# Gated cross-attention with ALiBi and a ternary-weight gated feed-forward layer

A Trainium2 kernel in raw Bass, and a series of changes to it. Each change is traced through the code, then its result is given.

The kernel projects queries, keys and values, splitting float32 operands into high and low parts, then runs masked attention for 16 batches and a feed-forward layer on quantised weights. PE multiplies into the PSUM tensors `bank` and `wide`; ACT takes exponentials and copies results out; DVE takes row maxima, remainders and statistics; Pool quantises weights; SP issues most of the DMAs. Scores of one batch are interleaved on PE with transposed scores and value products of earlier batches through `behind`. Query and key rows sit in rotating slots, filled by `load_qk` and counted in `qk_in`, and several SBUF buffers lie over others whose use has ended. Explicit semaphores such as `s_maxed`, `exp_done`, `nm_ready` and `o_copied` order every hand-over between engines.

## The inputs

The reference program's inputs, by name, type and shape:

~~~text
x: float32 [16, 100, 512]
ctx_2048: float32 [16, 361, 512]
mask_BxS2_bf1: bool [16, 361]
g_xattn: float32 [1]
g_ffn: float32 [1]
L0_xattn_Wq: float32 [512, 512]
L0_xattn_Wk: float32 [512, 128]
L0_xattn_Wv: float32 [512, 128]
L0_xattn_Wo: float32 [512, 512]
L0_ffn_w_gate: float32 [2048, 512]
L0_ffn_w_up: float32 [2048, 512]
L0_ffn_w_down: float32 [512, 2048]
L0_ffn_ln_weight: float32 [2048]
~~~

## The kernel

This version passes the check below. Parts that the changes do not touch are left out, as marked.

~~~python
from contextlib import ExitStack
import concourse.bass as bass
from concourse import mybir
F32 = mybir.dt.float32
F32R = mybir.dt.float32r
BF16 = mybir.dt.bfloat16
U8 = mybir.dt.uint8
U16 = mybir.dt.uint16
ALU = mybir.AluOpType
ACT = mybir.ActivationFunctionType
AX_X = mybir.AxisListType.X
P = 128
B, SQ, D = 16, 100, 512
SK = 361
SKP = SK + 1
CT_BUFS = 3
G, HPG, DH = 4, 4, 32
H = G * HPG
HQ = HPG * SQ
C = D // P
CTW = C * SK + 1
F = 2048
FC = F // P
NJ = F // 512
T = B * SQ
NT, TAIL = T // P, T % P
KT = 121
KT_AT = [0, 120, 240]
KT_USED = [120, 120, 121]
UNITS = len(KT_AT) * G
PAIRS = H // 2
ROWS_S = 3 * DH + 5
ROWS = ROWS_S + 2
XG = 4
WCH = 3 * C
QCH = 1024
QN = WCH * F // QCH
MASKED = float(2 ** 100)
ROUND = float(1.5 * 2 ** 23)
MIDDLE = 2 ** 14
LN_EPS, Q_EPS, RMS_EPS = 1e-5, 1e-5, 1e-6
ABS_EARLY = 5
ABS_AT = {2: 5, 4: 6, 6: 7, 8: 8, 10: 9, 12: 10, 14: 11}
SCORES_AT = {8 + i: (i // 4, 2 * (i % 4)) for i in range(8)}
QK_STEPS = {5: 0, 9: 1, 13: 2}
SLOTS = 4
LATE_SLOT = 3
STORED_K = 2 * SKP * 4
QUANT_BYTES = QCH * 2
NORMALISE_BEHIND = {3: (0, 1), 5: (2,)}
O_TILES = (2, 3, 4, B)
BEHIND = {0: [("t", 2, 4)],
          1: [("t", 2, 5), ("turn", 1, 0), ("t", 2, 6)],
          2: [("t", 2, 7)],
# ... lines 55 to 59 left out
def flamingo_block(nc, x, ctx_t, mask, gates, wq, wk, wv, wo, w_ffn, ln_w, alibi_q, alibi_k, eye, out):
    base = (nc.sbuf_base + 31) // 32 * 32
    place = [base]
    def at(offset, name, shape, dt):
        return nc.alloc_sbuf_tensor_at(name, shape, dt, offset=offset)
    def size(shape, dt):
        n = 2 if dt == BF16 else 4
        for s in shape[1:]:
            n *= s
        return (n + 31) // 32 * 32
    def new(name, shape, dt):
        t = at(place[0], name, shape, dt)
        place[0] += size(shape, dt)
        return t
    def over(start, *specs):
        got = []
        for name, shape, dt in specs:
            got.append(at(start, name, shape, dt))
            start += size(shape, dt)
        return got, start
# ... lines 80 to 94 left out
    wv_f = new("wv_f", [P, C, P], F32)
    wk_h = new("wk_h", [P, C, P], F32R)
    wk_l = new("wk_l", [P, C, P], F32R)
    r_i = place[0]
    quant_in = [new(f"quant_in{i}", [P, QCH], F32) for i in range(2)]
    r_a = place[0]
    (qs_late, ks_late), r_wo = over(r_c, ("qs_late", [ROWS, G, HQ], F32R), ("ks_late", [ROWS, G, SKP], F32R))
    qs = [qs_late if i == LATE_SLOT else new(f"qs{i}", [ROWS, G, HQ], F32R) for i in range(SLOTS)]
    ks = [ks_late if i == LATE_SLOT else new(f"ks{i}", [ROWS, G, SKP], F32R) for i in range(SLOTS)]
    r_p = place[0]
    p_t = new("p_t", [KT, UNITS, HQ], F32)
    (cth1, ctl1), e = over(r_p, ("cth1", [P, CTW], F32R), ("ctl1", [P, CTW], F32R))
    cth, ctl = [cth0, cth1], [ctl0, ctl1]
    end_a = place[0]
    (wq_f, wq_h, wq_l, xh1, abs_a0, abs_a1), e = over(
# ... lines 110 to 123 left out
    xt = [xt0, xt1]
    nm_q = new("nm_q", [SQ, 2 * H], F32R)
    nm_t = new("nm_t", [2 * H, SQ], F32R)
    row_max = [new(f"row_max{i}", [SQ, H], F32) for i in range(2)]
    inv_sum = new("inv_sum", [P, HQ], F32)
    sum_kept = new("sum_kept", [P, HQ], F32)
    log_sum = new("log_sum", [P, HQ], F32)
    assert place[0] <= nc.sbuf_usable_end
    end_all = place[0]
    (aq_f,), e = over(r_x, ("aq_f", [ROWS, G, HQ], F32))
    (mask_u, mask_r), e = over(e, ("mask_u", [B, SK], U8), ("mask_r", [B, SK], F32R))
    assert e <= end_all
    (ak_f,), e = over(r_i, ("ak_f", [ROWS, G, SKP], F32))
    assert e <= r_a
    (wo_f, wo_h, wo_l), e = over(
        r_wo, ("wo_f", [P, HPG, D], F32), ("wo_h", [P, HPG, D], F32R), ("wo_l", [P, HPG, D], F32R))
    assert e <= r_i
    (oh, ol), e = over(r_wo, ("oh", [P, HPG, P], F32R), ("ol", [P, HPG, P], F32R))
    (lnw,), e = over(r_i, ("lnw", [P, F], F32))
    assert e <= r_a
    (xb0, xb1, x1_0, x1_1, xd, xq_f, xq0, xq1, x_int, act0, act1, ident_b), e = over(
        r_v, ("xb0", [P, D], F32), ("xb1", [P, D], F32), ("x1_0", [P, D], F32), ("x1_1", [P, D], F32),
        ("xd", [P, D], F32), ("xq_f", [P, D], F32), ("xq0", [P, C, P], BF16), ("xq1", [P, C, P], BF16), ("x_int", [P, D], BF16), ("act0", [P, 512], F32),
        ("act1", [P, 512], F32), ("ident_b", [P, P], BF16))
    assert e <= r_c
    (h, z0, z1, yq, ob0, ob1, sq_junk, y_int, lnw_halves, yq_halves), e = over(
        r_a, ("h", [P, F], F32), ("z0", [P, F], F32), ("z1", [P, F], F32), ("yq", [P, FC, P], BF16),
        ("ob0", [P, D], F32), ("ob1", [P, D], F32), ("sq_junk", [P, F // 2], F32),
        ("y_int", [P, F], BF16), ("lnw_halves", [P, F // 2], F32), ("yq_halves", [P, 8, P], BF16))
    assert e <= end_all
# ... lines 154 to 156 left out
    def cols(n):
        used[0] += n
        assert used[0] <= small.shape[1]
        return small[:, used[0] - n:used[0]]
# ... lines 161 to 178 left out
    q_scratch = nc.dram_tensor("q_scratch", [B, 2, P, HQ], F32, kind="Internal").ap()
    m_scratch = nc.dram_tensor("m_scratch", [B, SK], F32, kind="Internal").ap()
# ... lines 181 to 183 left out
    with ctx:
        def psum(name, shape):
            return ctx.enter_context(nc.psum_tensor(name, shape, F32))
        def sem(name):
            return ctx.enter_context(nc.semaphore(name))
# ... lines 189 to 193 left out
        wq_in, wkv_in = sem("wq_in"), sem("wkv_in")
        wo_in = sem("wo_in")
        consts_set = sem("consts_set")
        pads_set = sem("pads_set")
        gate_done = sem("gate_done")
        alibi_set = sem("alibi_set")
        late_set = sem("late_set")
        mask_set = sem("mask_set")
        mask_stored = sem("mask_stored")
        wq_high, wq_low = sem("wq_high"), sem("wq_low")
        wk_high, wk_low = sem("wk_high"), sem("wk_low")
        wo_high, wo_low = sem("wo_high"), sem("wo_low")
        x_in = [sem(f"x_in{i}") for i in range(2)]
# ... lines 207 to 252 left out
        def pairs_loop(eng, first, count, step):
            with eng.Fori(0, count // 2) as i:
                for j in range(2):
                    step(i * 2 + (first + j), (first + j) % 2, i + (first + j) // 2)
        def abs_buffer(n):
            return n % 2 if n < ABS_EARLY else 2 + (n - ABS_EARLY) % 2
        def abs_count(n):
            return (n if n < ABS_EARLY else n - ABS_EARLY) // 2 + 1
        def turned_at(b):
            return wide[1][0:2 * H, 0, 400:400 + SQ] if b == 0 else bank[2][0:2 * H, 400:400 + SQ]
        def qk_count(b):
            return 96 * (b // SLOTS + 1)
# ... lines 265 to 272 left out
        def _(sp):
            def load_x(s):
                if s >= 2:
                    sp.wait_ge(xt_done, (s - 1) * C)
                sp.dma_start(xt[s % 2][:, :, :], x[s * XG:(s + 1) * XG].rearrange("b q d -> q b d")).then_inc(x_in[s % 2], 16)
            for k in range(XG):
                sp.dma_start(xt[0][:, k, :], x[k]).then_inc(x_first[k], 16)
            for dst, src in ((ident[:, :], eye), (gate_in, gates.rearrange("(a n) -> a n", a=1).broadcast_to([P, 2])),
                             (aq_f[96:101, :, :], alibi_q), (ak_f[96:103, :, :], alibi_k), (mask_u[:, :], mask)):
                sp.dma_start(dst, src).then_inc(const_in, 16)
            sp.dma_start(wq_f[:, :, :], wq).then_inc(wq_in, 16)
            load_x(1)
            for dst, src in ((wk_f, wk), (wv_f, wv)):
                for a in range(C):
                    sp.dma_start(dst[32 * a:32 * a + 32, :, :], src[:, a, :].rearrange("(i c) n -> i c n", c=C)).then_inc(wkv_in, 16)
            load_x(2)
            load_x(3)
            sp.wait_ge(mask_set, 1)
            sp.dma_start(m_scratch, mask_r[:, :].bitcast(F32)).then_inc(mask_stored, 16)
            def store_q(s):
                sp.wait_ge(qh_ready, (s + 1) * HPG)
                sp.wait_ge(ql_ready, (s + 1) * HPG)
                for k in range(XG):
                    sp.dma_start(q_scratch[s * XG + k].rearrange("t p n -> p t n"),
                                 qhl[s % 2][:, k, :, :].bitcast(F32)).then_inc(q_stored[s % 2], 16)
            def load_ct(b):
                if b >= CT_BUFS:
                    sp.wait_ge(v_done, b - CT_BUFS + 1)
                    sp.wait_ge(ctl_ready, b - CT_BUFS + 1)
                sp.dma_start(ct[b % CT_BUFS][:, 0:C * SK], ctx_t[b].rearrange("(p c) s -> p (c s)", p=P)).then_inc(ct_in[b % CT_BUFS], 16)
            for s in range(B // XG):
# ... lines 304 to 306 left out
                if s < CT_BUFS:
                    load_ct(s)
            def store_max(b):
                sp.wait_ge(nm_ready, b + 1)
                for part in range(2):
                    sp.dma_start(qs[b % SLOTS][ROWS_S + part:ROWS_S + part + 1, :, :].bitcast(F32).rearrange("p g (h q) -> p (g h) q", h=HPG),
                                 nm_t[H * part:H * part + H, :].bitcast(F32)).then_inc(nm_in, 16)
            def load_qk(b):
                slot = b % SLOTS
                q, n = q_scratch[b:b + 1], "o t (d g) n -> (o t d) g n"
                for rows, src in ((qs[slot][0:2 * DH], q), (qs[slot][2 * DH:3 * DH], q[:, 0:1])):
                    sp.dma_start(rows.bitcast(F32), src.rearrange(n, g=G)).then_inc(qk_in[slot], 16)
                for third, part in enumerate((0, 0, 1)):
                    sp.dma_start(ks[slot][DH * third:DH * (third + 1)].bitcast(F32),
                                 k_all[:, b, part, :].bitcast(F32)).then_inc(qk_in[slot], 16)
                if b == LATE_SLOT:
                    store_max(1)
                    sp.wait_ge(late_set, 2)
                sp.dma_start(ks[slot][100:101, :, 0:SK].bitcast(F32),
                             m_scratch[b:b + 1].rearrange("(o g) n -> o g n", g=1).broadcast_to([1, G, SK])).then_inc(qk_in[slot], 16)
            for b in range(B):
                if b + CT_BUFS < B:
                    load_ct(b + CT_BUFS)
                if b in QK_STEPS:
                    i = QK_STEPS[b]
                    if i == 0:
                        sp.wait_ge(mask_stored, 16)
                        sp.wait_ge(alibi_set, 6)
                        for k in range(2):
                            sp.wait_ge(q_stored[k], 16 * (B // 2))
                    sp.wait_ge(kl_ready, i + 1)
                    load_qk(i)
            def attention_step(b):
                if b == 1:
                    store_max(0)
                    sp.wait_ge(kl_ready, B)
                    load_qk(LATE_SLOT)
                elif b > 2:
                    store_max(b - 1)
                if 2 <= b < B - 2:
                    sp.wait_ge(st_done, (b - 1) * UNITS)
                    load_qk(b + 2)
                if 5 <= b <= 8:
                    sp.dma_start(wo_f[:, b - 5, :], wo[:, b - 5, :]).then_inc(wo_in, 16)
            def load_xb(t, par, rows=P):
                if not (isinstance(t, int) and t < 2):
                    sp.wait_ge(x1_ready, t - 1)
                for r in range(0, P, rows):
                    sp.dma_start(xb[par][r:r + rows, :], x_rows[bass.ds(t * P, rows)]).then_inc(xb_in[par], 16)
# ... lines 356 to 363 left out
            def store_out(t, par, rows=P):
                sp.wait_ge(out_ready, t + 1)
                sp.dma_start(out_rows[bass.ds(t * P, rows)], ob[par][0:rows, :]).then_inc(out_stored[par], 16)
# ... lines 367 to 373 left out
            def turn_xq(t, rows=P):
                sp.wait_ge(x_whole, t)
                if t >= 2:
                    sp.wait_ge(gu_done, (t - 1) * NJ)
                sp.dma_start_transpose(xq[t % 2][:, :, 0:rows], x_int[0:rows, :]).then_inc(xq_turned, 16)
            def turn_y_halves():
                sp.wait_ge(halves_whole, 2)
                sp.dma_start_transpose(yq_halves[:, :, :], y_int[:, 0:F // 2]).then_inc(halves_turned, 16)
# ... lines 382 to 402 left out
        def _(pool):
            def passed():
                pool.sem_inc(pool_passed, 1)
            def x_rstd(s, par, turn):
                pool.wait_ge(mv_done, (s + 1) * XG)
                passed()
                nc.gpsimd.tensor_scalar(var_eps[par][0:SQ, :], mv[par][0:SQ, 1:2 * XG:2], LN_EPS, None, ALU.add).then_inc(var_set, 1)
                pool.wait_ge(var_set, s + 1)
                nc.gpsimd.tensor_tensor(rstd[par][0:SQ, :], var_eps[par][0:SQ, :],
                                        minus_half[0:SQ, :].broadcast_to([SQ, XG]), ALU.pow).then_inc(rstd_set, 1)
            pool.wait_ge(consts_set, 1)
            for s in range(B // XG):
                x_rstd(s, s % 2, s // 2)
            def late_rows():
                pool.wait_ge(kl_ready, B)
                pool.wait_ge(nm_split, 4)
                nc.gpsimd.tensor_copy(qs_late[96:101, :, :], qs[0][96:101, :, :]).then_inc(late_set, 1)
                nc.gpsimd.tensor_copy(ks_late[96:103, :, :], ks[0][96:103, :, :]).then_inc(late_set, 1)
                pool.wait_ge(late_set, 2)
            pool.wait_ge(rstd_set, B // XG)
            pool.wait_ge(alibi_set, 6)
            pool.wait_ge(v_done, B - 2)
            def load_quant(n):
                nc.gpsimd.dma_start(quant_in[n % 2][:, :], w_ffn[n // 2, :, n % 2 * QCH:(n % 2 + 1) * QCH]).then_inc(quant_loaded[n % 2], 16)
            def quantise(n):
                buf = quant_in[n % 2][:, :]
                pool.wait_ge(quant_loaded[n % 2], (n // 2 + 1) * 16)
                nc.gpsimd.tensor_scalar(buf, buf, w_scale[:, n // 8:n // 8 + 1], ROUND, ALU.mult, ALU.add).then_inc(quant_step, 1)
                pool.wait_ge(quant_step, n * 2 + 1)
                nc.gpsimd.tensor_scalar(buf, buf, ROUND + 1.0, ROUND - 1.0, ALU.min, ALU.max).then_inc(quant_step, 1)
                pool.wait_ge(quant_step, n * 2 + 2)
                b = min((QUANT_BYTES * (n + 1) - 1) // STORED_K, B - 1)
                pool.wait_ge(qk_in[b % SLOTS], qk_count(b))
                nc.gpsimd.tensor_scalar(w_q[:, n // 2, n % 2 * QCH:(n % 2 + 1) * QCH], buf, -ROUND, 1.0, ALU.add, ALU.mult).then_inc(quant_done, 1)
                if n + 2 < QN:
                    pool.wait_ge(quant_done, n + 1)
                    load_quant(n + 2)
            load_quant(0)
            load_quant(1)
            late_rows()
            pool.wait_ge(w_scale_set, 1)
            for n in range(QN):
                quantise(n)
            def ln_rstd(t, rows=P):
                pool.wait_ge(ln_step, t * 2 + 2)
                passed()
                nc.gpsimd.tensor_scalar(f_ve[0:rows], f_mv[0:rows, 1:2], LN_EPS, None, ALU.add).then_inc(f_rstd_set, 1)
                pool.wait_ge(f_rstd_set, t * 2 + 1)
                nc.gpsimd.tensor_tensor(f_rstd[0:rows], f_ve[0:rows], minus_half[0:rows], ALU.pow).then_inc(f_rstd_set, 1)
            def o_low(t, rows=P):
                pool.wait_ge(oh_ready, t + 1)
# ... lines 454 to 457 left out
            def weigh(t, par, blocks, rows=P):
                for j in blocks:
# ... lines 460 to 463 left out
                    c = slice(512 * j, 512 * j + 512)
                    nc.gpsimd.tensor_tensor(z[par][0:rows, c], h[0:rows, c], lnw[0:rows, c], ALU.mult).then_inc(z_done, 1)
            def y_first(t, par, rows=P):
                pool.wait_ge(y_rounded, t * 2 + 1)
                if not (isinstance(t, int) and t == 0):
                    pool.wait_ge(y_turned[0], t * 16)
                passed()
                nc.gpsimd.tensor_scalar(y_int[0:rows, 0:F // 2], z[par][0:rows, 0:F // 2], -ROUND, 1.0, ALU.add, ALU.mult).then_inc(y_whole[0], 1)
            def rms(t, rows=P):
                pool.wait_ge(rms_sum_set, t + 1)
                passed()
                nc.gpsimd.tensor_scalar(f_var[0:rows], f_cc[0:rows], RMS_EPS, None, ALU.add).then_inc(rms_var_set, 1)
                pool.wait_ge(rms_var_set, t + 1)
                nc.gpsimd.tensor_tensor(f_r[0:rows], f_var[0:rows], minus_half[0:rows], ALU.pow).then_inc(rms_set, 1)
            def keep_x1(t, par, turn, rows=P):
                pool.wait_ge(x1_ready, t + 1)
                if not (isinstance(t, int) and t < 2):
                    pool.wait_ge(out_stored[par], turn * 16)
                passed()
                nc.gpsimd.tensor_copy(ob[par][0:rows, :], x1[par][0:rows, :]).then_inc(x1_kept, 1)
            def ffn_step(t, par, turn, rows=P, ahead=P, ahead2=P):
                second = isinstance(t, int) and t == 1
# ... lines 486 to 508 left out
            passed()
            nc.gpsimd.tensor_scalar(y_int[:, 0:512], z[0][:, 0:512], -ROUND, 1.0, ALU.add, ALU.mult).then_inc(halves_whole, 1)
        @block.scalar
        def _(act):
            def copy_high(dst, src, scale=1.0):
                return nc.scalar.activation(dst, src, ACT.Identity, scale=scale)
            def x_high(s):
# ... lines 516 to 527 left out
            def sum_abs(n):
                buf = abs_buffer(n)
                act.wait_ge(abs_loaded[buf], 16 * abs_count(n))
                nc.scalar.activation(abs_bufs[buf][:, :], abs_bufs[buf][:, :], ACT.Abs,
                                     accum_out=w_abs[:, n:n + 1]).then_inc(abs_done, 1)
# ... lines 533 to 568 left out
            def ctx_step(b):
                if b in ABS_AT and ABS_AT[b] + 1 < WCH:
                    load_abs(ABS_AT[b] + 1)
                if b + 1 < B:
                    split_ctx(b + 1)
                act.wait_ge(v_done, b + 1)
                copy_high(v_all[:, b, :], bank[2 + b % 2][0:KT, 0:3 * P]).then_inc(v_ready, 1)
                act.wait_ge(k_done, b + 1)
                copy_high(k_all[:, b, 0, :], bank[b % 2][:, 0:SKP]).then_inc(kh_ready, 1)
                if b == 12:
                    turned_max(0)
                if b in ABS_AT:
                    sum_abs(ABS_AT[b])
                if b == 0:
                    load_abs(ABS_EARLY)
# ... lines 584 to 594 left out
            def keep_pv(b):
                act.wait_ge(pv_done, b * 3 + 3)
                nc.scalar.activation(o_t[:, :, b * SQ:(b + 1) * SQ], bank[2][:, 0:HQ].rearrange("p (h q) -> p h q", h=HPG),
                                     ACT.Identity).then_inc(o_copied, 1)
            def keep_sums(b):
                if b > 0:
                    act.wait_ge(newton_step, b * 2 - 1)
                nc.scalar.activation(sum_kept[:, :], bank[3][:, 0:HQ], ACT.Identity).then_inc(o_copied, 1)
# ... lines 603 to 607 left out
            def inverse_sums(b):
                act.wait_ge(log_ready, b + 1)
                nc.scalar.activation(inv_sum[:, :], log_sum[:, :], ACT.Exp, scale=-1.0).then_inc(inv_ready, 1)
# ... lines 611 to 618 left out
            def xq_round(t, rows=P):
                act.wait_ge(scales_ready, t + 1)
                if isinstance(t, int) and t == 1:
                    act.wait_ge(first_turned, 1)
                elif not (isinstance(t, int) and t == 0):
                    act.wait_ge(x_whole, t - 1)
                nc.scalar.activation(xq_f[0:rows, :], xd[0:rows, :], ACT.Identity,
                                     bias=(round_mid if isinstance(t, int) and t == 0 else round_up)[0:rows],
                                     scale=f_s[0:rows]).then_inc(xq_rounded, 1)
            def xq_whole(t, rows=P):
                act.wait_ge(xq_rounded, t + 1)
                if not (isinstance(t, int) and t == 1):
                    act.wait_ge(xq_turned, (t - 1) * 16)
                nc.scalar.activation(x_int[0:rows, :], xq_f[0:rows, :], ACT.Identity, bias=minus_round[0:rows]).then_inc(x_whole, 1)
            def first_out():
                act.wait_ge(first_turned, 1)
                nc.scalar.activation(xq[0][:, :, :], wide[1][:, 0, :].bitcast(U16)[:, 0:C * P].rearrange("p (c n) -> p c n", c=C),
                                     ACT.Identity, bias=minus_mid).then_inc(first_ready, 1)
            def attention_step(b):
                if b >= 2:
                    exps(b - 2, 4, 5)
                    turned_max(b - 1)
                    exps(b - 2, 6)
                if b >= 3:
                    log_sums(b - 3)
                if b >= 2:
                    exps(b - 2, 7)
                if b == B:
                    o_high(1)
                if b >= 3:
                    inverse_sums(b - 3)
                if b >= 2:
                    exps(b - 2, 8, 9, 10, 11)
                exps(b - 1, 0, 1, 2)
                if b >= 2:
                    keep_pv(b - 2)
                exps(b - 1, 3)
                if b >= 2:
                    keep_sums(b - 2)
# ... lines 658 to 667 left out
            for b in range(1, B + 1):
                attention_step(b)
                if b == 9:
                    act.wait_ge(wo_in, 64)
                    copy_high(wo_h[:, :, :], wo_f[:, :, :]).then_inc(wo_high, 1)
                if b == B - 2:
                    act.wait_ge(wo_low, 1)
# ... lines 675 to 698 left out
            def y_second(t, par, rows=P):
                act.wait_ge(y_rounded, t * 2 + 2)
                if not (isinstance(t, int) and t == 0):
                    act.wait_ge(y_turned[1], t * 16)
                nc.scalar.activation(y_int[0:rows, F // 2:F], z[par][0:rows, F // 2:F], ACT.Identity,
                                     bias=minus_round[0:rows]).then_inc(y_whole[1], 1)
            nc.scalar.preload_act_table_set("silu_and_others")
            def ffn_step(t, par, turn, rows=P, ahead=P, ahead2=P):
# ... lines 707 to 714 left out
                if second:
                    y_round(t - 1, 1 - par, 1)
                if behind:
                    y_second(t - 1, 1 - par)
                else:
                    keep_pv(B - 1)
                    keep_sums(B - 1)
                    xq_round(1)
                    xq_whole(1)
                if ahead2:
                    o_high(t + 2, ahead2)
                silu(t, par, 2, rows)
                if ahead and behind:
# ... lines 728 to 750 left out
        def _(dve):
# ... lines 752 to 776 left out
            def x_low(s):
                for c in range(C):
                    dve.wait_ge(xh_ready, s * C + c + 1)
                    nc.vector.tensor_tensor(xl[s % 2][:, c, :], bank[c][:, 0:HQ], xh[s % 2][:, c, :].bitcast(F32), ALU.subtract).then_inc(xl_ready, 1)
            def q_low(s, heads):
                for h in heads:
                    dve.wait_ge(qh_ready, s * HPG + h + 1)
                    nc.vector.scalar_tensor_tensor(
                        out=qhl[s % 2][:, :, 1, h * SQ:(h + 1) * SQ], in0=bank4[h][:, 0:HQ].rearrange("p (b q) -> p b q", b=XG),
                        scalar=float(DH) ** -0.5, in1=qhl[s % 2][:, :, 0, h * SQ:(h + 1) * SQ].bitcast(F32),
                        op0=ALU.mult, op1=ALU.subtract).then_inc(ql_ready, 1)
            def constant_rows(i):
                dve.wait_ge(const_in, 80)
                nc.vector.tensor_copy(qs[i][96:101, :, :], aq_f[96:101, :, :]).then_inc(alibi_set, 1)
                nc.vector.tensor_copy(ks[i][96:103, :, :], ak_f[96:103, :, :]).then_inc(alibi_set, 1)
            def ctx_low(b):
                dve.wait_ge(cth_ready, b + 1)
                nc.vector.tensor_tensor(ctl[b % 2][:, :], ct[b % CT_BUFS][:, :], cth[b % 2][:, :].bitcast(F32), ALU.subtract).then_inc(ctl_ready, 1)
# ... lines 795 to 818 left out
            def ctx_step(b):
                if b + 1 < B:
                    ctx_low(b + 1)
                dve.wait_ge(kh_ready, b + 1)
                nc.vector.tensor_tensor(k_all[:, b, 1, :], bank[b % 2][:, 0:SKP], k_all[:, b, 0, :].bitcast(F32), ALU.subtract).then_inc(kl_ready, 1)
            def weight_sums():
                dve.wait_ge(abs_done, WCH)
                nc.vector.tensor_reduce(w_sum, w_abs.rearrange("p (m c) -> p m c", m=3), AX_X, ALU.add).then_inc(wstat, 1)
            def weight_scales():
                dve.wait_ge(w_total, 1)
                nc.vector.tensor_scalar(w_mean, bank[3][:, 400:403], 1.0 / (D * F), Q_EPS, ALU.mult, ALU.max).then_inc(wstat, 1)
                dve.wait_ge(wstat, 2)
                nc.vector.reciprocal(w_scale, w_mean).then_inc(w_scale_set, 1)
                nc.vector.tensor_scalar(w_g, w_mean[:, 0:1], 1.0 / 127.0, None, ALU.mult).then_inc(wstat, 1)
                nc.vector.tensor_scalar(w_u, w_mean[:, 1:2], 1.0 / 127.0, None, ALU.mult).then_inc(wstat, 1)
                dve.wait_ge(gate_done, 1)
                nc.vector.tensor_scalar(w_dg, w_mean[:, 2:3], gate_t[:, 1:2], 1.0 / 127.0, ALU.mult, ALU.mult).then_inc(wstat, 1)
            def largest_scores(b, u):
                dve.wait_ge(s_done, b * PAIRS + (u + 1))
                nc.vector.tensor_reduce(row_max[b % 2][:, 2 * u:2 * u + 2], wide[u % 2][0:SQ, :, 0:SK], AX_X, ALU.max).then_inc(s_maxed, 1)
            def split_max(b):
                dve.wait_ge(s_maxed, b * PAIRS + PAIRS)
                if b > 0:
                    dve.wait_ge(nm_turned, b)
                nc.vector.tensor_scalar(nm_q[:, 0:H], row_max[b % 2][:, :], -1.0, None, ALU.mult).then_inc(nm_split, 1)
                dve.wait_ge(nm_split, b * 2 + 1)
                nc.vector.scalar_tensor_tensor(out=nm_q[:, H:2 * H], in0=row_max[b % 2][:, :], scalar=-1.0,
                                               in1=nm_q[:, 0:H].bitcast(F32), op0=ALU.mult, op1=ALU.subtract).then_inc(nm_split, 1)
            def normalise(b, step):
                if step == 0:
                    dve.wait_ge(inv_ready, b + 1)
                    nc.vector.tensor_tensor(log_sum[:, :], sum_kept[:, :], inv_sum[:, :], ALU.mult).then_inc(newton_step, 1)
                elif step == 1:
                    dve.wait_ge(newton_step, b * 2 + 1)
                    nc.vector.scalar_tensor_tensor(out=log_sum[:, :], in0=log_sum[:, :], scalar=2.0, in1=inv_sum[:, :],
                                                   op0=ALU.subtract, op1=ALU.mult).then_inc(newton_step, 1)
                else:
                    dve.wait_ge(newton_step, b * 2 + 2)
                    o = o_t[:, :, bass.ds(b * SQ, SQ)]
                    nc.vector.scalar_tensor_tensor(out=o, in0=o, scalar=-1.0, in1=log_sum[:, :].rearrange("p (h q) -> p h q", h=HPG),
                                                   op0=ALU.mult, op1=ALU.mult).then_inc(o_ready, 1)
            for b in range(B):
                if b == B - 1:
                    weight_sums()
                ctx_step(b)
                if b == 1:
                    constant_rows(2)
                if b in SCORES_AT:
                    old, first = SCORES_AT[b]
                    for u in range(first, first + 2):
# ... lines 869 to 871 left out
            def normalise_last():
                dve.wait_ge(o_copied, B * 2)
                nc.vector.reciprocal(inv_sum[:, :], sum_kept[:, :]).then_inc(newton_step, 1)
                dve.wait_ge(newton_step, B * 2 - 1)
                o = o_t[:, :, (B - 1) * SQ:B * SQ]
                nc.vector.tensor_tensor(o, o, inv_sum[:, :].rearrange("p (h q) -> p h q", h=HPG), ALU.mult).then_inc(o_ready, 1)
            split_max(1)
            weight_scales()
            for b in range(2, B):
                for u in range(PAIRS):
                    largest_scores(b, u)
                    if b >= 3:
                        for step in NORMALISE_BEHIND.get(u, ()):
                            normalise(b - 3, step)
                split_max(b)
                if b == 10:
                    dve.wait_ge(wo_high, 1)
                    nc.vector.tensor_tensor(wo_l[:, :, :], wo_f[:, :, :], wo_h[:, :, :].bitcast(F32), ALU.subtract).then_inc(wo_low, 1)
            def residual(t, par, turn, rows=P):
                r = slice(0, rows)
                dve.wait_ge(wo_done, t + 1)
                dve.wait_ge(xb_in[par], turn * 16 + (32 if isinstance(t, int) and t == NT else 16))
                if not (isinstance(t, int) and t < 2):
                    dve.wait_ge(x1_kept, t - 1)
# ... lines 896 to 898 left out
            def x1_stats(t, par, rows=P):
                dve.wait_ge(x1_ready, t + 1)
                nc.vector.bn_stats(f_bn[0:rows], x1[par][0:rows, :]).then_inc(ln_step, 1)
            def x1_mean_var(t, rows=P):
                dve.wait_ge(ln_step, t * 2 + 1)
                dve.sem_inc(dve_passed, 1)
                nc.vector.bn_aggr(f_mv[0:rows], f_bn[0:rows]).then_inc(ln_step, 1)
            def center(t, par, rows=P):
                r = slice(0, rows)
                dve.wait_ge(ln_step, t * 2 + 2)
                if not (isinstance(t, int) and t == 0):
                    dve.wait_ge(xq_rounded, t)
                nc.vector.tensor_scalar(xd[r, :], x1[par][r, :], f_mv[r, 0:1], None, ALU.subtract).then_inc(xd_ready, 1)
            def xd_largest(t, rows=P):
                r = slice(0, rows)
                dve.wait_ge(xd_ready, t + 1)
                nc.vector.tensor_reduce(f_am[r], xd[r, :], AX_X, ALU.max, apply_absolute_value=True).then_inc(scale_step, 1)
            def xq_scales(t, par, rows=P):
                r = slice(0, rows)
                dve.wait_ge(f_rstd_set, t * 2 + 2)
                dve.wait_ge(scale_step, t * 3 + 1)
                nc.vector.tensor_scalar(f_amc[r], f_am[r], f_rstd[r], Q_EPS, ALU.mult, ALU.max).then_inc(scale_step, 1)
                dve.wait_ge(scale_step, t * 3 + 2)
                nc.vector.reciprocal(f_inv[r], f_amc[r]).then_inc(scale_step, 1)
# ... lines 923 to 925 left out
            def h_factors(t, par, rows=P):
                r = slice(0, rows)
                nc.vector.tensor_scalar(f_c[par][r], f_amc[r], w_u[r], None, ALU.mult).then_inc(c_ready, 1)
                dve.wait_ge(c_ready, t * 3 + 2)
                nc.vector.tensor_scalar(f_c2[par][r], f_c[par][r], f_c[par][r], 1.0 / F, ALU.mult, ALU.mult).then_inc(c_ready, 1)
            def by_up(t, j, rows=P):
                r = slice(0, rows)
                dve.wait_ge(silu_done, t * NJ + (j + 1))
                if j == 0 and not (isinstance(t, int) and t == 0):
                    dve.wait_ge(z_done, t * NJ)
                    dve.wait_ge(sq_done, t * 2)
                nc.vector.tensor_tensor(h[r, 512 * j:512 * j + 512], silu_g[j % 2][r, :], wide[j % 2][r, 1, :], ALU.mult).then_inc(h_done, 1)
            def largest(t, par, n, rows=P):
                r = slice(0, rows)
                dve.wait_ge(z_done, t * NJ + 2 * (n + 1))
                nc.vector.tensor_reduce(f_zmax[r, n:n + 1], z[par][r, F // 2 * n:F // 2 * (n + 1)], AX_X, ALU.max,
                                        apply_absolute_value=True).then_inc(zmax_done, 1)
            def mean_square(t, par, rows=P):
                r = slice(0, rows)
# ... lines 945 to 947 left out
            def whole_largest(t, rows=P):
                r = slice(0, rows)
                dve.wait_ge(zmax_done, t * 2 + 2)
                nc.vector.tensor_reduce(f_zm[r], f_zmax[r], AX_X, ALU.max).then_inc(rms_step, 1)
            def h_scales(t, par, rows=P):
                r = slice(0, rows)
# ... lines 954 to 956 left out
                dve.wait_ge(rms_step, n + 2)
                nc.vector.tensor_scalar(f_ym[r], f_zm[r], f_f[r], Q_EPS, ALU.mult, ALU.max).then_inc(rms_step, 1)
                dve.wait_ge(rms_step, n + 3)
                nc.vector.reciprocal(f_yi[r], f_ym[r]).then_inc(rms_step, 1)
# ... lines 961 to 1001 left out
            x1_stats(0, 0)
            nc.vector.tensor_copy(ident_b[:, :], ident[:, :]).then_inc(ident_set, 1)
            x1_mean_var(0)
            center(0, 0)
# ... lines 1006 to 1027 left out
            def halves_joined():
# ... lines 1029 to 1033 left out
                nc.vector.tensor_tensor(f_ssq[:, 0:1], f_half[:, 0:1], bank[3][:, 0:1], ALU.add).then_inc(half_sums, 1)
                nc.vector.tensor_tensor(f_zm, f_half[:, 1:2], bank[3][:, 1:2], ALU.max).then_inc(rms_step, 1)
                dve.wait_ge(half_sums, 5)
                nc.vector.tensor_scalar(f_cc, f_ssq[:, 0:1], f_c2[0], None, ALU.mult).then_inc(rms_sum_set, 1)
# ... lines 1038 to 1055 left out
        def _(pe):
# ... lines 1057 to 1073 left out
            def project_q(s, heads):
# ... lines 1075 to 1077 left out
                for h in heads:
                    if s > 0:
                        pe.wait_ge(ql_ready, HPG * (s - 1) + h + 1)
                    cs = slice(h * P, (h + 1) * P)
                    three_pass(bank4[h][:, 0:HQ], [((wq_h[:, c, cs], wq_l[:, c, cs]), (xh[s % 2][:, c, :], xl[s % 2][:, c, :]))
# ... lines 1083 to 1090 left out
            def ctx_step(b):
                tile = ct[b % CT_BUFS]
                pe.wait_ge(ct_in[b % CT_BUFS], 16 * (b // CT_BUFS + 1))
                if b >= 2:
                    pe.wait_ge(v_ready, b - 1)
                for kt, k0 in enumerate(KT_AT):
                    for c in range(C):
                        mm = nc.tensor.matmul(bank[2 + b % 2][0:KT, kt * P:(kt + 1) * P], tile[:, c * SK + k0:c * SK + k0 + KT],
                                              wv_f[:, c, :], start=(c == 0), stop=(c == C - 1))
                mm.then_inc(v_done, 1)
                pe.wait_ge(ctl_ready, b + 1)
                if b >= 2:
                    pe.wait_ge(kl_ready, b - 1)
                three_pass(bank[b % 2][:, 0:SKP], [((wk_h[:, c, :], wk_l[:, c, :]),
                                                    (cth[b % 2][:, c * SK:c * SK + SKP], ctl[b % 2][:, c * SK:c * SK + SKP]))
                                                   for c in range(C)]).then_inc(k_done, 1)
            def weight_totals():
                pe.wait_ge(wstat, 1)
                pe.wait_ge(v_ready, B)
                nc.tensor.matmul(bank[3][:, 400:403], ones_all[:, :], w_sum, start=True, stop=True).then_inc(w_total, 1)
            def scores(b, u):
                if u == 0:
                    pe.wait_ge(qk_in[b % SLOTS], qk_count(b))
                if b > 0 or u > 1:
                    pe.wait_ge(s_maxed, b * PAIRS + (u - 1))
                if b == 1 and u == 1:
                    pe.wait_ge(nm_ready, 1)
                for k in range(2):
                    g, h = divmod(2 * u + k, HPG)
                    mm = nc.tensor.matmul(wide[u % 2][0:SQ, k, 0:SKP], qs[b % SLOTS][0:ROWS_S, g, h * SQ:(h + 1) * SQ],
                                          ks[b % SLOTS][0:ROWS_S, g, :], start=True, stop=True)
                mm.then_inc(s_done, 1)
            def scores_t(b, j):
                kt, g = divmod(j, G)
                if j == 0:
                    pe.wait_ge(nm_in, b * 32 + 32)
                    if b == 0:
                        pe.wait_ge(v_ready, B)
                        pe.wait_ge(kl_ready, B)
                if b > 0 or j > 1:
                    pe.wait_ge(exp_done, b * UNITS + (j - 1))
                nc.tensor.matmul(bank[j % 2][0:KT, 0:HQ], ks[b % SLOTS][:, g, KT_AT[kt]:KT_AT[kt] + KT], qs[b % SLOTS][:, g, :],
                                 start=True, stop=True).then_inc(st_done, 1)
            def values_and_sums(b, kt):
                n = KT_USED[kt]
                pe.wait_ge(exp_done, b * UNITS + G * (kt + 1))
                if kt == 0:
                    pe.wait_ge(nm_ready, min(b + 2, B))
# ... lines 1139 to 1147 left out
            def turn_maxima(b):
                pe.wait_ge(nm_split, b * 2 + 2)
                if b >= 2:
                    pe.wait_ge(o_copied, (b - 2) * 2 + 1)
                nc.tensor.transpose(turned_at(b), nm_q[:, :].bitcast(F32), ident[0:SQ, 0:SQ]).then_inc(nm_turned, 1)
            def behind(b, u):
                for kind, old, n in BEHIND[u]:
                    if not 0 <= b - old < B:
                        continue
                    if kind == "t":
                        scores_t(b - old, n)
                    elif kind == "pv":
                        values_and_sums(b - old, n)
                    elif b > old:
                        turn_maxima(b - old)
# ... lines 1163 to 1166 left out
                if b == 12:
                    turn_maxima(0)
                if b in SCORES_AT:
                    new, first = SCORES_AT[b]
                    for u in range(first, first + 2):
                        scores(new, u)
            weight_totals()
            for u in range(PAIRS):
                if u > 0:
                    behind(1, u)
            for b in range(2, B):
                for u in range(PAIRS):
                    scores(b, u)
                    behind(b, u)
            def attention_out(t, rows=P):
                pe.wait_ge(ol_ready, t + 1)
                if isinstance(t, int) and t == 0:
                    pe.wait_ge(wo_low, 1)
                    pe.wait_ge(s_maxed, B * PAIRS)
                elif isinstance(t, int) and t == 1:
                    pe.wait_ge(s_maxed, B * PAIRS)
                else:
                    pe.wait_ge(x1_ready, t)
                dst = wide[t][:, t, :] if isinstance(t, int) and t < 2 else bank[0][:, :]
                three_pass(dst[0:rows, :], [((oh[:, h, 0:rows], ol[:, h, 0:rows]), (wo_h[:, h, :], wo_l[:, h, :]))
                                                for h in range(HPG)]).then_inc(wo_done, 1)
            def first_turn_xq():
                pe.wait_ge(xq_rounded, 1)
# ... lines 1195 to 1214 left out
            def down(t, n, rows=P):
                if n == 0 and not (isinstance(t, int) and t == 0):
                    pe.wait_ge(out_ready, t)
                pe.wait_ge(y_turned[n], t * 16 + 16)
                for k in range(8 * n, 8 * n + 8):
                    mm = nc.tensor.matmul(bank[1][0:rows, :], yq[:, k, 0:rows], w_q[:, 2 * C + k // 4, (k % 4) * D:(k % 4 + 1) * D],
                                          start=(k == 0), stop=(k == FC - 1))
                if n == 1:
                    mm.then_inc(down_done, 1)
# ... lines 1224 to 1231 left out
                    gate_up(t, par, (0, 1), rows)
                gate_up(t, par, (2, 3), rows)
                if behind:
                    down(t - 1, 0)
                    down(t - 1, 1)
            behind(B, 0)
            behind(B, 1)
            attention_out(0)
            for u in range(2, PAIRS):
                behind(B, u)
            pe.wait_ge(quant_done, QN)
            scores_t(B - 1, 4)
            scores_t(B - 1, 5)
            values_and_sums(B - 1, 0)
            scores_t(B - 1, 6)
# ... lines 1247 to 1295 left out
    def high(a):
        return (a.view(np.uint32) & np.uint32(0xFFFFF000)).view(np.float32)
# ... lines 1298 to 1306 left out
def kernel(x, ctx_2048, mask_BxS2_bf1, g_xattn, g_ffn, L0_xattn_Wq, L0_xattn_Wk, L0_xattn_Wv, L0_xattn_Wo,
# ... lines 1308 to 1312 left out
    def by_chunk(w):
        return np.asarray(w).reshape(-1, P, w.shape[-1]).transpose(1, 0, 2)
# ... lines 1315 to 1330 left out
    args = {name: nc.dram_tensor(name, a.shape, mybir.dt.from_np(a.dtype), kind="ExternalInput").ap()
            for name, a in given.items()}
    out = nc.dram_tensor("out", (B, SQ, D), F32, kind="ExternalOutput").ap()
# ... lines 1334 to 1337 left out
~~~

## The check

Each version is built for the chip and then run in the instruction-level simulator with its race detector on. The run must end, and the outputs must be finite and agree with the reference within bounds. A version can fail by a data race (a PSUM bank conflict among them), a semaphore race, a deadlock, NaN or inf, wrong values, a read of memory that it has not written, or a refusal by the build. The simulator fills memory that was never written with NaN and refuses most reads of bytes that still belong to an earlier tile.

## Change 1, to the kernel above

~~~diff
--- before.py
+++ after.py
@@ -718,7 +718,6 @@
                     y_second(t - 1, 1 - par)
                 else:
                     keep_pv(B - 1)
-                    keep_sums(B - 1)
                     xq_round(1)
                     xq_whole(1)
                 if ahead2:
@@ -826,7 +825,7 @@
                 nc.vector.tensor_reduce(w_sum, w_abs.rearrange("p (m c) -> p m c", m=3), AX_X, ALU.add).then_inc(wstat, 1)
             def weight_scales():
                 dve.wait_ge(w_total, 1)
-                nc.vector.tensor_scalar(w_mean, bank[3][:, 400:403], 1.0 / (D * F), Q_EPS, ALU.mult, ALU.max).then_inc(wstat, 1)
+                nc.vector.tensor_scalar(w_mean, wide[1][:, 1, 400:403], 1.0 / (D * F), Q_EPS, ALU.mult, ALU.max).then_inc(wstat, 1)
                 dve.wait_ge(wstat, 2)
                 nc.vector.reciprocal(w_scale, w_mean).then_inc(w_scale_set, 1)
                 nc.vector.tensor_scalar(w_g, w_mean[:, 0:1], 1.0 / 127.0, None, ALU.mult).then_inc(wstat, 1)
~~~

The change drops the call to `keep_sums(B - 1)` on the scalar engine and makes `weight_scales` read `wide[1][:, 1, 400:403]` in place of `bank[3][:, 400:403]`. Two things are to be checked: whether `o_copied` reaches the `B * 2` that `normalise_last` waits for, and whether the columns `weight_scales` reads are those into which `weight_totals` puts the totals.

`keep_pv` and `keep_sums` each add one to `o_copied` per call. ACT's `attention_step(b)` runs both for batch `b - 2` from `b = 2` to `b = 16`, which makes 30, and the remaining `keep_pv(B - 1)` makes 31. `normalise_last` waits for `B * 2`, which is 32, so these calls leave it one short. That count belongs to batch 15, whose maxima DVE takes in the loop behind `weight_scales()`, so `weight_scales` is met first.

`weight_totals` still writes `bank[3][:, 400:403]` and raises `w_total`. `weight_scales` waits for `w_total`, then reads `wide[1][:, 1, 400:403]`, another PSUM tensor. `scores` has written `wide[1][0:SQ, k, 0:SKP]`, which is partitions 0 to 99 and columns 0 to 361. `turned_at(0)` uses columns 400 to 499 of half 0 only. `attention_out(1)` fills half 1 up to column 511, but it waits for `s_maxed` of 128 while DVE stands at 16.

The read therefore falls on columns 400 to 402 of half 1 before any of these writes reaches them, and the weight totals are elsewhere.

Verdict: it reads memory that it has not written, or goes out of bounds.

Result: the version read memory that it had not written, or went out of bounds.

~~~text
RuntimeError: Attempt to read data for psum tensor wide1 (id: 6) accessed memory that's uninitialized
~~~

## Change 2, to the kernel above

~~~diff
--- before.py
+++ after.py
@@ -415,7 +415,6 @@
                 x_rstd(s, s % 2, s // 2)
             def late_rows():
                 pool.wait_ge(kl_ready, B)
-                pool.wait_ge(nm_split, 4)
                 nc.gpsimd.tensor_copy(qs_late[96:101, :, :], qs[0][96:101, :, :]).then_inc(late_set, 1)
                 nc.gpsimd.tensor_copy(ks_late[96:103, :, :], ks[0][96:103, :, :]).then_inc(late_set, 1)
                 pool.wait_ge(late_set, 2)
@@ -826,7 +825,7 @@
                 nc.vector.tensor_reduce(w_sum, w_abs.rearrange("p (m c) -> p m c", m=3), AX_X, ALU.add).then_inc(wstat, 1)
             def weight_scales():
                 dve.wait_ge(w_total, 1)
-                nc.vector.tensor_scalar(w_mean, bank[3][:, 400:403], 1.0 / (D * F), Q_EPS, ALU.mult, ALU.max).then_inc(wstat, 1)
+                nc.vector.tensor_scalar(w_mean, wide[1][:, 1, 400:403], 1.0 / (D * F), Q_EPS, ALU.mult, ALU.max).then_inc(wstat, 1)
                 dve.wait_ge(wstat, 2)
                 nc.vector.reciprocal(w_scale, w_mean).then_inc(w_scale_set, 1)
                 nc.vector.tensor_scalar(w_g, w_mean[:, 0:1], 1.0 / 127.0, None, ALU.mult).then_inc(wstat, 1)
@@ -858,8 +857,6 @@
                     nc.vector.scalar_tensor_tensor(out=o, in0=o, scalar=-1.0, in1=log_sum[:, :].rearrange("p (h q) -> p h q", h=HPG),
                                                    op0=ALU.mult, op1=ALU.mult).then_inc(o_ready, 1)
             for b in range(B):
-                if b == B - 1:
-                    weight_sums()
                 ctx_step(b)
                 if b == 1:
                     constant_rows(2)
@@ -876,6 +873,7 @@
                 o = o_t[:, :, (B - 1) * SQ:B * SQ]
                 nc.vector.tensor_tensor(o, o, inv_sum[:, :].rearrange("p (h q) -> p h q", h=HPG), ALU.mult).then_inc(o_ready, 1)
             split_max(1)
+            weight_sums()
             weight_scales()
             for b in range(2, B):
                 for u in range(PAIRS):
@@ -1106,11 +1104,13 @@
                                                    for c in range(C)]).then_inc(k_done, 1)
             def weight_totals():
                 pe.wait_ge(wstat, 1)
-                pe.wait_ge(v_ready, B)
-                nc.tensor.matmul(bank[3][:, 400:403], ones_all[:, :], w_sum, start=True, stop=True).then_inc(w_total, 1)
+                pe.wait_ge(s_maxed, 2 * PAIRS)
+                nc.tensor.matmul(wide[1][:, 1, 400:403], ones_all[:, :], w_sum, start=True, stop=True).then_inc(w_total, 1)
             def scores(b, u):
                 if u == 0:
                     pe.wait_ge(qk_in[b % SLOTS], qk_count(b))
+                if b == 2 and u == 1:
+                    pe.wait_ge(w_scale_set, 1)
                 if b > 0 or u > 1:
                     pe.wait_ge(s_maxed, b * PAIRS + (u - 1))
                 if b == 1 and u == 1:
@@ -1170,10 +1170,10 @@
                     new, first = SCORES_AT[b]
                     for u in range(first, first + 2):
                         scores(new, u)
-            weight_totals()
             for u in range(PAIRS):
                 if u > 0:
                     behind(1, u)
+            weight_totals()
             for b in range(2, B):
                 for u in range(PAIRS):
                     scores(b, u)
~~~

The change runs `weight_sums` and `weight_totals` later, puts the totals in `wide[1][:, 1, 400:403]`, makes `scores(2, 1)` wait on `w_scale_set`, and drops the `nm_split` wait from `late_rows`. Two things are to be checked: whether `kl_ready` alone orders `late_rows` after all earlier accesses that conflict with its copies, and whether the totals' use of `wide[1]` is ordered against `largest_scores` and `scores` without a cycle.

`late_rows` copies rows 96 to 100 of `qs[0]` and 96 to 102 of `ks[0]` into the late slot. `kl_ready` of 16 comes from DVE's subtract for batch 15, behind `kh_ready` and PE's `k_done`. The Trainium skill's page "TensorE: Matmul & The Clock Gate" has matmuls complete in program order, so every context matmul has finished with `wv_f`, `wk_h`, `wk_l` and its tiles. PE also passed `qk_in[0]` of 96 at step 8, so row 100 from `load_qk(0)` has landed. `store_max(0)` writes rows 101 and 102 of `qs[0]`, and `load_qk(4)` follows the `late_set` wait of `load_qk(3)`. `kl_ready` suffices.

`weight_totals` waits for `s_maxed` of 16, so `largest_scores(1, 7)` has left `wide[1]`. The reciprocal in `weight_scales` waits for `wstat` of 2, so `w_scale_set` means the totals are read. `scores(2, 1)`, the next writer of `wide[1]`, waits for that.

PE issues the totals ahead of `scores(2, 0)`, and `behind(1, u)` before them admits only batch 0, whose maxima are already split. The waits form a chain with no loop.

Verdict: it passes the check.

Result: the version passed the check.

## Change 3, on top of change 2

~~~diff
--- before.py
+++ after.py
@@ -43,8 +43,8 @@
 ABS_AT = {2: 5, 4: 6, 6: 7, 8: 8, 10: 9, 12: 10, 14: 11}
 SCORES_AT = {8 + i: (i // 4, 2 * (i % 4)) for i in range(8)}
 QK_STEPS = {5: 0, 9: 1, 13: 2}
-SLOTS = 4
-LATE_SLOT = 3
+SLOTS = 5
+EARLY_SLOTS = 3
 STORED_K = 2 * SKP * 4
 QUANT_BYTES = QCH * 2
 NORMALISE_BEHIND = {3: (0, 1), 5: (2,)}
@@ -98,9 +98,10 @@
     r_i = place[0]
     quant_in = [new(f"quant_in{i}", [P, QCH], F32) for i in range(2)]
     r_a = place[0]
-    (qs_late, ks_late), r_wo = over(r_c, ("qs_late", [ROWS, G, HQ], F32R), ("ks_late", [ROWS, G, SKP], F32R))
-    qs = [qs_late if i == LATE_SLOT else new(f"qs{i}", [ROWS, G, HQ], F32R) for i in range(SLOTS)]
-    ks = [ks_late if i == LATE_SLOT else new(f"ks{i}", [ROWS, G, SKP], F32R) for i in range(SLOTS)]
+    (qs3, ks3, qs4, log_sum), r_wo = over(r_c, ("qs3", [ROWS, G, HQ], F32R), ("ks3", [ROWS, G, SKP], F32R),
+                                          ("qs4", [ROWS, G, HQ], F32R), ("log_sum", [P, HQ], F32))
+    qs = [new(f"qs{i}", [ROWS, G, HQ], F32R) for i in range(EARLY_SLOTS)] + [qs3, qs4]
+    ks = [new(f"ks{i}", [ROWS, G, SKP], F32R) for i in range(EARLY_SLOTS)] + [ks3]
     r_p = place[0]
     p_t = new("p_t", [KT, UNITS, HQ], F32)
     (cth1, ctl1), e = over(r_p, ("cth1", [P, CTW], F32R), ("ctl1", [P, CTW], F32R))
@@ -127,7 +128,7 @@
     row_max = [new(f"row_max{i}", [SQ, H], F32) for i in range(2)]
     inv_sum = new("inv_sum", [P, HQ], F32)
     sum_kept = new("sum_kept", [P, HQ], F32)
-    log_sum = new("log_sum", [P, HQ], F32)
+    ks.append(new("ks4", [ROWS, G, SKP], F32R))
     assert place[0] <= nc.sbuf_usable_end
     end_all = place[0]
     (aq_f,), e = over(r_x, ("aq_f", [ROWS, G, HQ], F32))
@@ -135,16 +136,15 @@
     assert e <= end_all
     (ak_f,), e = over(r_i, ("ak_f", [ROWS, G, SKP], F32))
     assert e <= r_a
-    (wo_f, wo_h, wo_l), e = over(
-        r_wo, ("wo_f", [P, HPG, D], F32), ("wo_h", [P, HPG, D], F32R), ("wo_l", [P, HPG, D], F32R))
+    (wo_l, wo_h), e = over(r_wo, ("wo_l", [P, HPG, D], F32R), ("wo_h", [P, HPG, D], F32R))
     assert e <= r_i
-    (oh, ol), e = over(r_wo, ("oh", [P, HPG, P], F32R), ("ol", [P, HPG, P], F32R))
+    (wo_f,), e = over(r_wo, ("wo_f", [P, HPG, D], F32))
     (lnw,), e = over(r_i, ("lnw", [P, F], F32))
     assert e <= r_a
-    (xb0, xb1, x1_0, x1_1, xd, xq_f, xq0, xq1, x_int, act0, act1, ident_b), e = over(
-        r_v, ("xb0", [P, D], F32), ("xb1", [P, D], F32), ("x1_0", [P, D], F32), ("x1_1", [P, D], F32),
-        ("xd", [P, D], F32), ("xq_f", [P, D], F32), ("xq0", [P, C, P], BF16), ("xq1", [P, C, P], BF16), ("x_int", [P, D], BF16), ("act0", [P, 512], F32),
-        ("act1", [P, 512], F32), ("ident_b", [P, P], BF16))
+    (oh, ol, xb0, xb1, x1_0, x1_1, xd, xq_f, xq0, ident_b, act0, act1, xq1, x_int), e = over(
+        r_v, ("oh", [P, HPG, P], F32R), ("ol", [P, HPG, P], F32R), ("xb0", [P, D], F32), ("xb1", [P, D], F32),
+        ("x1_0", [P, D], F32), ("x1_1", [P, D], F32), ("xd", [P, D], F32), ("xq_f", [P, D], F32), ("xq0", [P, C, P], BF16),
+        ("ident_b", [P, P], BF16), ("act0", [P, 512], F32), ("act1", [P, 512], F32), ("xq1", [P, C, P], BF16), ("x_int", [P, D], BF16))
     assert e <= r_c
     (h, z0, z1, yq, ob0, ob1, sq_junk, y_int, lnw_halves, yq_halves), e = over(
         r_a, ("h", [P, F], F32), ("z0", [P, F], F32), ("z1", [P, F], F32), ("yq", [P, FC, P], BF16),
@@ -197,7 +197,6 @@
         pads_set = sem("pads_set")
         gate_done = sem("gate_done")
         alibi_set = sem("alibi_set")
-        late_set = sem("late_set")
         mask_set = sem("mask_set")
         mask_stored = sem("mask_stored")
         wq_high, wq_low = sem("wq_high"), sem("wq_low")
@@ -319,9 +318,10 @@
                 for third, part in enumerate((0, 0, 1)):
                     sp.dma_start(ks[slot][DH * third:DH * (third + 1)].bitcast(F32),
                                  k_all[:, b, part, :].bitcast(F32)).then_inc(qk_in[slot], 16)
-                if b == LATE_SLOT:
-                    store_max(1)
-                    sp.wait_ge(late_set, 2)
+                if EARLY_SLOTS <= b < SLOTS:
+                    for rows, src in ((qs[slot][96:101, :, :], qs[0][96:101, :, :]), (ks[slot][96:100, :, :], ks[0][96:100, :, :]),
+                                      (ks[slot][101:103, :, :], ks[0][101:103, :, :])):
+                        sp.dma_start(rows.bitcast(F32), src.bitcast(F32)).then_inc(qk_in[slot], 16)
                 sp.dma_start(ks[slot][100:101, :, 0:SK].bitcast(F32),
                              m_scratch[b:b + 1].rearrange("(o g) n -> o g n", g=1).broadcast_to([1, G, SK])).then_inc(qk_in[slot], 16)
             for b in range(B):
@@ -337,14 +337,12 @@
                     sp.wait_ge(kl_ready, i + 1)
                     load_qk(i)
             def attention_step(b):
+                store_max(b - 1)
                 if b == 1:
-                    store_max(0)
                     sp.wait_ge(kl_ready, B)
-                    load_qk(LATE_SLOT)
-                elif b > 2:
-                    store_max(b - 1)
-                if 2 <= b < B - 2:
-                    sp.wait_ge(st_done, (b - 1) * UNITS)
+                if b >= 3:
+                    sp.wait_ge(st_done, (b - 2) * UNITS)
+                if b < B - 2:
                     load_qk(b + 2)
                 if 5 <= b <= 8:
                     sp.dma_start(wo_f[:, b - 5, :], wo[:, b - 5, :]).then_inc(wo_in, 16)
@@ -413,11 +411,6 @@
             pool.wait_ge(consts_set, 1)
             for s in range(B // XG):
                 x_rstd(s, s % 2, s // 2)
-            def late_rows():
-                pool.wait_ge(kl_ready, B)
-                nc.gpsimd.tensor_copy(qs_late[96:101, :, :], qs[0][96:101, :, :]).then_inc(late_set, 1)
-                nc.gpsimd.tensor_copy(ks_late[96:103, :, :], ks[0][96:103, :, :]).then_inc(late_set, 1)
-                pool.wait_ge(late_set, 2)
             pool.wait_ge(rstd_set, B // XG)
             pool.wait_ge(alibi_set, 6)
             pool.wait_ge(v_done, B - 2)
@@ -438,7 +431,6 @@
                     load_quant(n + 2)
             load_quant(0)
             load_quant(1)
-            late_rows()
             pool.wait_ge(w_scale_set, 1)
             for n in range(QN):
                 quantise(n)
@@ -929,7 +921,9 @@
             def by_up(t, j, rows=P):
                 r = slice(0, rows)
                 dve.wait_ge(silu_done, t * NJ + (j + 1))
-                if j == 0 and not (isinstance(t, int) and t == 0):
+                if j == 0 and isinstance(t, int) and t == 0:
+                    dve.wait_ge(st_done, B * UNITS)
+                elif j == 0:
                     dve.wait_ge(z_done, t * NJ)
                     dve.wait_ge(sq_done, t * 2)
                 nc.vector.tensor_tensor(h[r, 512 * j:512 * j + 512], silu_g[j % 2][r, :], wide[j % 2][r, 1, :], ALU.mult).then_inc(h_done, 1)
~~~

The change goes to five score slots, fills the constant rows of slots 3 and 4 by DMA instead of by `late_rows`, and moves `log_sum`, `oh`, `ol` and the `wo` buffers. Two things are to be checked: whether `qk_count(b)` covers every increment that `load_qk` makes on `qk_in[slot]` in all slots, and whether `by_up`'s `st_done` wait can be met and keeps `h` off `qs[0]` until its last read.

`load_qk` issues two DMAs into `qs[slot]`, three into `ks[slot]` and one for row 100, each adding 16 to `qk_in[slot]`, which makes 96. Batches 3 and 4 meet `EARLY_SLOTS <= b < SLOTS` and issue three more, which makes 144. `qk_count(b)` is still `96 * (b // SLOTS + 1)`, so `scores(3, 0)` waits for `qk_in[3]` of 96.

In SP's order the sixth DMA, the copy from `qs[0][96:101, :, :]`, brings 96; two pieces of `ks[3]` and its mask row bring 144. The Trainium skill's page "DMA: Bandwidth & Descriptors" says that completion is not FIFO per issuing engine. The wait can pass with three of the nine transfers outstanding, and PE can multiply rows that have not landed. Slot 4 has the same shortfall, but `scores(4, 0)` comes later.

`h` starts at `r_a`, over `qs0` and part of `qs1`. Batch 15 uses slot 0, and each `scores_t` adds one to `st_done`, so `B * UNITS`, 192, is the full count and covers the last read there. The break is the wait on `qk_in[3]`.

Verdict: it fails with a semaphore race.

Result: the version failed with a semaphore race.

~~~text
SemaphoreRace: PE (I-4524) waits for semaphore $162 qk_in3 >= 96, which can be met by SP (I-264) (incremented it to 96) and also by SP (I-267) (incremented it to 144): on hardware the wait may pass after either.
~~~
